# A change to a kernel

A Trainium2 kernel in raw Bass. Each change is traced through the code before it is run; then its result is given, and at the end why.

## The inputs

The reference program's inputs, by name, type and shape:

~~~text
x: float32 [2, 64, 1024]
ctx_4096: float32 [2, 1024, 1024]
L0_xattn_x1_scale: float32 [1]
L0_xattn_x1_zp: float32 [1]
L0_xattn_x2_scale: float32 [1]
L0_xattn_x2_zp: float32 [1]
L0_attn_wq: float32 [1024, 1024]
L0_attn_bq: float32 [1024]
L0_attn_wk: float32 [1024, 256]
L0_attn_bk: float32 [256]
L0_attn_wv: float32 [1024, 256]
L0_attn_bv: float32 [256]
L0_ffn_A: float32 [64, 16, 1024]
L0_ffn_B: float32 [64, 1024, 16]
L0_ffn_Wr: float32 [64, 1024]
L1_xattn_affine_w: float32 [16]
L1_xattn_affine_b: float32 [1]
L1_attn_Wq: float32 [1024, 1024]
L1_attn_Wk: float32 [1024, 256]
L1_attn_Wv: float32 [1024, 256]
L1_attn_Wo: float32 [1024, 1024]
L1_ffn_route_w: float32 [8, 1024]
L1_ffn_A: float32 [8, 16, 1024]
L1_ffn_Bw: float32 [8, 1024, 16]
~~~

## The kernel

This version passes the check below. Parts that the changes do not touch are left out, as marked.

~~~python
from contextlib import ExitStack
import numpy as np
import concourse.bass as bass
from concourse import mybir
F32 = mybir.dt.float32
BF16 = mybir.dt.bfloat16
U32 = mybir.dt.uint32
ALU = mybir.AluOpType
ACT = mybir.ActivationFunctionType
AX = mybir.AxisListType
P = 128
NB = 2
S = 64
D = 1024
KT = D // P
HALF = 512
H, KV, DH = 32, 8, 32
DKV = KV * DH
NPTS = 1024
NN = 16
TILES = NB * NPTS // P
KROWS = 24
FEAT = 56
LO, HI = 128, 8
EXPERTS, RANK = 64, 16
EXP1 = 8
SCALING0 = 2.0
QMAX = 255.0
QMID = 128.0
EPS = 1e-5
ATTN_SCALE = float(1.0 / np.sqrt(np.float32(DH)))
LOWEST = -3.0e38
U8 = mybir.dt.uint8
PAIRS = TILES // 2
PICKS = ((0, 2), (2, 4), (4, 5), (5, 6), (6, 7), (7, 8))
GROUPS = ((0, 8), (8, 12), (12, 14), (14, 16))
LOW_BANK = (7, 4, 5, 3)
NORM_BANK = (4, 2, 2, 2, 2)
MASKED = -1.0e30
NORM_OF = (0, 1, 2, 4, 5)
CHUNKS = tuple((i // 4, 2 * (i % 4), 2) for i in range(7)) + ((1, 6, 1), (1, 7, 1))
C_ID, C_COS, C_SIN, C_MASK, C_IOTA, C_PCOL, C_SELJ, C_SELK = 0, 128, 160, 192, 256, 264, 265, 273
C_ALL = 289
def shape_constants():
# ... lines 45 to 50 left out
    c[:, C_COS:C_COS + DH] = np.tile(np.cos(ang), (1, 2))
# ... lines 52 to 61 left out
def build(nc, A, out):
    with ExitStack() as ctx:
        sems = {}
        def sem(name):
            if name not in sems:
                sems[name] = ctx.enter_context(nc.semaphore(name))
            return sems[name]
        def sb(name, shape, dt=F32):
            return ctx.enter_context(nc.sbuf_tensor(name, shape, dt))
# ... lines 71 to 119 left out
        banks = ctx.enter_context(nc.psum_tensor("banks", [P, 4 * NPTS], F32))
        pair = [banks[:, NPTS * i:NPTS * (i + 1)] for i in range(4)]
        def expert_out(h, i):
            return bank[i + h][:, :].rearrange("p (q i) -> p i q", i=8)
        def dist_buf(t):
            return pair[1 if t in (1, 3, 14) else 0]
        bank = [pair[i // 2][:, (i % 2) * HALF:(i % 2 + 1) * HALF] for i in range(8)]
        c2 = arc[:, :].bitcast(BF16).rearrange("p (b k n) -> p b k n", b=NB, k=KT)
        BT = arc[:, :].rearrange("p (c n) -> p c n", c=KT)
        Wo = arc[:, :].rearrange("p (k n) -> p k n", k=KT)
        AT = ard[:, :].rearrange("p (k n) -> p k n", k=KT)
# ... lines 131 to 141 left out
        def ctx_chunk(i):
            b, k, n = CHUNKS[i]
            return (ard if b else ring)[:, k * D:(k + n) * D]
        bias = bufY[0:1, 0:1536]
        c1T = xnT[:, :].bitcast(BF16).rearrange("p (k b m) -> p k b m", k=KT, b=NB)
# ... lines 147 to 149 left out
        PT = bufX[:, :].rearrange("p (r c m) -> p r c m", r=4, c=4)
        PT_AT = (0, 3, 1, 2)
        def half_of(u):
            return pair[u % 2][:, :].rearrange("p (r m) -> p r m", r=2)[:, :, 256 * (u // 2):256 * (u // 2) + 256]
        BT1 = bperm[:, :]
        permuted = [(are if u < 4 else ring)[:, 1024 * (u % 4):1024 * (u % 4) + 1024] for u in range(8)] + [bperm[:, :]]
        knn_L, knn_R = ([knn_rows[32 * b:32 * b + KROWS, HALF * i:HALF * (i + 1)].bitcast(BF16) for b in range(NB)]
                        for i in range(2))
# ... lines 158 to 162 left out
        FEAT_PAIR = (3, 2)
        w1T = knn_rows[:, 0:KT * (EXP1 + P)].rearrange("p (k n) -> p k n", k=KT)
        def layer_weights(l):
            if l == 0:
                return (lambda k, h: W0[:, k, h * HALF:(h + 1) * HALF], lambda k: W0[:, k, D:D + DKV],
                        lambda k: W0[:, k, D + DKV:D + 2 * DKV])
            return (lambda k, h: Wq1[:, k, h * HALF:(h + 1) * HALF], lambda k: Wkv1[:, k, 0:DKV],
                    lambda k: Wkv1[:, k, DKV:2 * DKV])
        ctx_v = A["ctx_4096"].rearrange("b (k p) n -> b p k n", p=P)
        out_v = out.rearrange("b s d -> (b s) d")
        lo_scratch = nc.dram_tensor("lo_scratch", (NB, P, P), BF16, kind="Internal").ap()
# ... lines 174 to 176 left out
            def load(dst, src, name):
                sp.dma_start(dst, src).then_inc(sem(name), 16)
            for b in range(NB):
                load(pts[:, 0:2, b * 8:b * 8 + 8], A["ctx_4096"][b, 0:2, :].rearrange("c (p i) -> p c i", p=P), "ld_xy")
            def load_ctx(i):
                b, k, n = CHUNKS[i]
                load(ctx_chunk(i).rearrange("p (k n) -> p k n", k=n), ctx_v[b, :, k:k + n, :], f"ld_ctx{i}")
# ... lines 184 to 208 left out
            def low_rows(i):
                t0, t1 = GROUPS[i]
                b, r = t0 // 8, slice((t0 % 8) * NN, (t0 % 8) * NN + (t1 - t0) * NN)
                sp.wait_ge(sem("loT_ready"), i + 1)
                sp.dma_start(lo_scratch[b, r, :], loT[0:(t1 - t0) * NN, i, :]).then_inc(sem("flat_done"), 16)
                sp.wait_ge(sem("flat_done"), 16 * (i + 1))
                sp.wait_ge(sem("prep_filled"), 24 + 8 * b)
                for q in range(t0 // 2, t1 // 2):
                    c = q % 4
                    load(LOb[b][:, 4096 * c:4096 * c + 4096],
                         lo_scratch[b, 32 * c:32 * c + 32, :].rearrange("p n -> (p n)").partition_broadcast(P), f"row_done{q}")
# ... lines 220 to 231 left out
        def _(pe):
            mm, tp = nc.tensor.matmul, nc.tensor.transpose
            def dist(t):
                b, u, n4 = t // 8, (t // 4) % 2, t % 4
                if t % 8 == 0:
                    pe.wait_ge(sem(f"rows_l{b}"), 1)
                    pe.wait_ge(sem(f"rows_r{b}"), 1)
                if t == 14:
                    pe.wait_ge(sem("prep_evac"), 32)
                elif t >= 5:
                    pe.wait_ge(sem("dist_free"), 14 if t == 15 else t)
                elif t >= 2:
                    pe.wait_ge(sem("dist_free"), t - 1)
                q = knn_L[b].rearrange("r (u i n) -> r u n i", u=2, n=4)[:, u, n4, :]
                for h in range(2):
                    m = mm(dist_buf(t)[:, h * HALF:(h + 1) * HALF], q, knn_R[b][:, h * HALF:(h + 1) * HALF],
                           start=True, stop=True)
                m.then_inc(sem("dist_ready"), 1)
            def hold_clock(n, bk, low=0):
                for _ in range(n):
                    mm(bank[bk][low:P, 0:2 * P], idle_pat[:, low:P], idle_pat[:, :], start=True, stop=True)
            def transpose_points(b):
                for i in range(8):
                    m = tp(pair[FEAT_PAIR[b]][0:FEAT, i * P:(i + 1) * P], feat[:, 8 * b + i, :], ident)
                m.then_inc(sem(f"points{b}_filled"), 1)
            def transpose_x(n):
                for h in range(2):
                    pe.wait_ge(sem("xn_ready"), 2 * NORM_OF[n] + h + 1)
                    for k in range(4 * h, 4 * h + 4):
                        m = tp(bank[NORM_BANK[n] + h][:, (k % 4) * P:(k % 4 + 1) * P], xn[:, k * P:(k + 1) * P], ident)
                    m.then_inc(sem("xnT_filled"), 1)
            def prep(g, bk):
# ... lines 264 to 268 left out
                for q in range(4):
                    if g < 16:
                        k, c = 2 * j + q // 2, q % 2
                        src = slot[s][:, c * D + k * P:c * D + (k + 1) * P]
                    else:
                        o = (g % 2) * HALF + q * P
                        src = permuted[(g - 16) // 2][:, o:o + P]
                    m = tp(bank[bk][:, q * P:(q + 1) * P], src, ident)
                m.then_inc(sem("prep_filled"), 1)
            def preps(first, n, banks, at=()):
                for i in range(n):
                    if i in at:
                        dist(at[i])
                    if i >= len(banks):
                        pe.wait_ge(sem("prep_evac"), first + i - len(banks) + 1)
                    prep(first + i, banks[i % len(banks)])
            def transpose_q(l):
                pe.wait_ge(sem("rope_done"), 3 * l + 2)
                for h in range(2):
                    for c in range(4):
                        m = tp(bank[2 + h][:, c * P:(c + 1) * P], bufX[:, (4 * h + c) * P:(4 * h + c + 1) * P], ident)
                    m.then_inc(sem("qT_filled"), 1)
            def transpose_k(l):
                pe.wait_ge(sem("rope_done"), 3 * l + 3)
                for a in range(2):
                    m = tp(bank[6][:, a * P:(a + 1) * P], bufX[:, D + a * P:D + (a + 1) * P], ident)
                m.then_inc(sem("kT_filled"), 1)
            qkv_out = [bank[4], bank[5], bank[6][:, 0:DKV], bank[7][:, 0:DKV]]
            def add_bias(g):
                k0, n = ((0, HALF), (HALF, HALF), (D, DKV), (D + DKV, DKV))[g]
                mm(qkv_out[g], onesr[:, :], bias[:, k0:k0 + n], start=True, stop=False)
            def qkv(l, at):
                wq, wk, wv = layer_weights(l)
                groups = [(lambda k: wq(k, 0), "q_filled", "ld_wq"), (lambda k: wq(k, 1), "q_filled", "ld_wq"),
                          (wk, "k_filled", "ld_wk"), (wv, "qkv_done", "ld_wv")]
                for g, (w, filled, loaded) in enumerate(groups):
                    o = qkv_out[g]
                    pe.wait_ge(sem(loaded), 16 * (l + 1))
                    for k in range(KT):
                        if (g, k) in at:
                            dist(at[g, k])
                        m = mm(o, xnTk[:, k, :], w(k), start=(l == 1 and k == 0), stop=(k == KT - 1))
                    m.then_inc(sem(filled), 1)
            def transpose_low(i):
                t0, t1 = GROUPS[i]
                pe.wait_ge(sem("lo_ready"), i + 1)
                tp(bank[LOW_BANK[i]][0:(t1 - t0) * NN, 0:P], lof[:, t0 * NN:t1 * NN], ident).then_inc(sem("loT_filled"), 1)
            def second_attention():
                wq, wk, wv = layer_weights(1)
                def project(o, w, ks, filled):
                    for k in ks:
                        m = mm(o, xnTk[:, k, :], w(k), start=(k == 0), stop=(k == KT - 1))
                    if ks[-1] == KT - 1:
                        m.then_inc(sem(filled), 1)
                def queries_transposed(a):
                    pe.wait_ge(sem("rope_done"), 5 + a)
                    for c in range(4):
                        m = tp(bank[4 + a][:, c * P:(c + 1) * P], bufX[:, (4 * a + c) * P:(4 * a + c + 1) * P], ident)
                    m.then_inc(sem("qT_filled"), 1)
                def scores(u):
                    a, rp = u // 2, u % 2
                    pe.wait_ge(sem("qkT_ready"), 5 + a)
                    for r2 in range(2):
                        r = 2 * rp + r2
                        for j in range(4):
                            for b in range(NB):
                                m = mm(bank[r][S * b:S * b + S, (4 * a + j) * S:(4 * a + j + 1) * S],
                                       qT[32 * r:32 * r + 32, 4 * a + j, S * b:S * b + S],
                                       kTt[32 * r:32 * r + 32, a, S * b:S * b + S], start=True, stop=True)
                    m.then_inc(sem("scores_filled"), 1)
                def probs_transposed(u):
                    pe.wait_ge(sem("probs_ready"), 4 + u + 1)
                    for c in range(4):
                        o = 256 * (u // 2) + c % 2 * P
                        m = tp(bank[2 * (u % 2) + c // 2][:, o:o + P], bufY[:, u * HALF + c * P:u * HALF + (c + 1) * P], ident)
                    m.then_inc(sem("PT_filled"), 1)
                def values(u):
                    a, rp = u // 2, u % 2
                    pe.wait_ge(sem("v_ready"), 8)
                    pe.wait_ge(sem("PT_ready"), 4 + u + 1)
                    for c in range(4):
                        r, jj = 2 * rp + c // 2, c % 2
                        g = 4 * a + r
                        for dup in range(2):
                            o = 256 * a + (2 * r + jj) * DH
                            for b in range(NB):
                                m = mm(bank[6 + dup][S * b:S * b + S, o:o + DH],
                                       PT[S * dup:S * dup + S, PT_AT[u], c, S * b:S * b + S],
                                       vsb[S * dup:S * dup + S, b, g * DH:(g + 1) * DH], start=True, stop=True)
                    if rp:
                        m.then_inc(sem("attn_filled"), 1)
                def heads_transposed(a):
                    pe.wait_ge(sem("heads_ready"), a + 1)
                    for c in range(4):
                        m = tp(bank[0 if a else 4][:, c * P:(c + 1) * P], xn[:, (4 * a + c) * P:(4 * a + c + 1) * P], ident)
                    m.then_inc(sem("oT_filled"), 1)
                def out_projection(h, cs):
                    for c in cs:
                        m = mm(bank[4 + h][:, :], xnTk[:, c, :], Wo[:, c, h * HALF:(h + 1) * HALF], start=(c == 0), stop=(c == KT - 1))
                    if cs[-1] == KT - 1:
                        m.then_inc(sem("wo_filled"), 1)
                every = range(KT)
                pe.wait_ge(sem("ld_wk"), 32)
                project(bank[6][:, 0:DKV], wk, every, "k_filled")
                pe.wait_ge(sem("ld_wq"), 32)
                project(bank[4], lambda k: wq(k, 0), every, "q_filled")
                pe.wait_ge(sem("ld_wv"), 32)
                project(bank[7][:, 0:DKV], wv, every, "qkv_done")
                pe.wait_ge(sem("rope_done"), 4)
                for a in range(2):
                    m = tp(bank[6][:, 256 + a * P:256 + (a + 1) * P], bufX[:, D + a * P:D + (a + 1) * P], ident)
                m.then_inc(sem("kT_filled"), 1)
                queries_transposed(0)
                project(bank[5], lambda k: wq(k, 1), range(0, 4), "q_filled")
                pe.wait_ge(sem("qkT_ready"), 4)
                scores(0)
                scores(1)
                project(bank[5], lambda k: wq(k, 1), range(4, KT), "q_filled")
                probs_transposed(0)
                probs_transposed(1)
                queries_transposed(1)
                values(0)
                values(1)
                scores(2)
                heads_transposed(0)
                scores(3)
                pe.wait_ge(sem("ld_wo"), 16)
                pe.wait_ge(sem("oT_ready"), 1)
                out_projection(0, range(0, 4))
                probs_transposed(2)
                out_projection(1, range(0, 2))
                probs_transposed(3)
                out_projection(1, range(2, 4))
                values(2)
                values(3)
                heads_transposed(1)
                pe.wait_ge(sem("oT_ready"), 2)
                for h in range(2):
                    out_projection(h, range(4, KT))
            def attention(l, at, prep_a, prep_b):
                qkv(l, at)
                if prep_a:
                    pe.wait_ge(sem("ld_wr"), 16)
                    pe.wait_ge(sem("qk_copied"), 2)
                    for k in range(KT):
                        m = tp(bank[4][:, k * EXPERTS:(k + 1) * EXPERTS], wrraw[:, k * P:(k + 1) * P],
                               ident[0:EXPERTS, 0:EXPERTS])
                    m.then_inc(sem("wrT_filled"), 1)
                    preps(*prep_a, {7: 9})
                    pe.wait_ge(sem("prep_evac"), prep_a[0] + prep_a[1])
                if l == 0:
                    transpose_q(l)
                    transpose_k(l)
                pe.wait_ge(sem("qkT_ready"), 3 * (l + 1))
                def scores(r):
                    for a in range(2):
                        for j in range(4):
                            for b in range(NB):
                                m = mm(bank[2 + r][S * b:S * b + S, (4 * a + j) * S:(4 * a + j + 1) * S],
                                       qT[32 * r:32 * r + 32, 4 * a + j, S * b:S * b + S],
                                       kTt[32 * r:32 * r + 32, a, S * b:S * b + S], start=True, stop=True)
                    m.then_inc(sem("scores_filled"), 1)
                def probs_transposed(r):
                    pe.wait_ge(sem("probs_ready"), 4 * l + r + 1)
                    for c in range(4):
                        m = tp(bank[2 + r][:, c * P:(c + 1) * P], bufY[:, r * HALF + c * P:r * HALF + (c + 1) * P], ident)
                    m.then_inc(sem("PT_filled"), 1)
                for r in range(4):
                    scores(r)
                    hold_clock(3, 6)
                dist(10)
                hold_clock(3, 6)
                pe.wait_ge(sem("v_ready"), 4)
                preps(*prep_b)
                probs_transposed(0)
                pe.wait_ge(sem("prep_evac"), prep_b[0] + prep_b[1])
                pe.wait_ge(sem("v_ready"), 4 * (l + 1))
                for r in range(4):
                    if r < 3:
                        probs_transposed(r + 1)
                    pe.wait_ge(sem("PT_ready"), 4 * l + r + 1)
                    for c in range(4):
                        g = 4 * (c // 2) + r
                        o = (2 * g + c % 2) * DH
                        for dup in range(2):
                            for b in range(NB):
                                m = mm(bank[(2 if r // 2 else 6) + dup][S * b:S * b + S, o:o + DH],
                                       PT[S * dup:S * dup + S, r, c, S * b:S * b + S],
                                       vsb[S * dup:S * dup + S, b, g * DH:(g + 1) * DH], start=True, stop=True)
                    if r % 2:
                        m.then_inc(sem("attn_filled"), 1)
            pe.wait_ge(sem("ones_set"), 1)
            pe.wait_ge(sem("ld_scal"), 64)
            mm(bank[4][:, 0:4], onesr[:, :], scale_row, start=True, stop=True).then_inc(sem("scal_spread"), 1)
            pe.wait_ge(sem("ld_cst"), 16)
            pe.wait_ge(sem("feat_ones"), 3)
            pe.wait_ge(sem("feat_sq"), 2)
            pe.wait_ge(sem("feat_left"), 3)
            pe.wait_ge(sem("feat_right"), 3)
            transpose_points(0)
            dist(0)
            dist(1)
            pe.wait_ge(sem("scal_ready"), 5)
            transpose_x(0)
            dist(2)
            pe.wait_ge(sem("xnT_ready"), 4)
            for b in range(NB):
                for k in range(KT):
                    m = mm(bank[7][:, b:b + 1], c1T[:, k, b, :], c1T[:, k, 1 - b, S * b:S * b + 1], start=(k == 0), stop=(k == KT - 1))
            m.then_inc(sem("xsum_filled"), 1)
            for i, (b, k0, n) in enumerate(CHUNKS):
                if k0 == 0 and b == 1:
                    pe.wait_ge(sem("xsum_read"), NB)
                pe.wait_ge(sem("c2_ready"), i + 1)
                for k in range(k0, k0 + n):
                    for h in range(2):
                        m = mm(bank[4 + 2 * b + h][:, :], c1T[:, k, b, :], c2[:, b, k, h * HALF:(h + 1) * HALF],
                               start=(k == 0), stop=(k == KT - 1))
                if k == KT - 1:
                    m.then_inc(sem("xattn0_filled"), 1)
                if i == 3:
                    dist(3)
            pe.wait_ge(sem("sum0_free"), 1)
            transpose_points(1)
            dist(4)
            pe.wait_ge(sem("dist_free"), 4)
            hold_clock(10, 2)
            pe.wait_ge(sem("ld_bias"), 48)
            pe.wait_ge(sem("rows_l1"), 1)
            pe.wait_ge(sem("rows_r1"), 1)
            add_bias(0)
            add_bias(1)
            hold_clock(10, 2)
            pe.wait_ge(sem("stats_ready"), 2)
            add_bias(2)
            add_bias(3)
            hold_clock(9, 2)
            transpose_x(1)
            pe.wait_ge(sem("xnT_ready"), 6)
            attention(0, {(0, 4): 5, (1, 3): 6, (2, 2): 7, (3, 6): 8}, (0, 8, (2, 3, 5)), (8, 2, (6, 7)))
            preps(10, 6, (4, 5))
            transpose_x(2)
            pe.wait_ge(sem("xnT_ready"), 8)
            pe.wait_ge(sem("prep_evac"), 16)
            for k in range(KT):
                m = mm(bank[6][:, 0:EXPERTS], xnTk[:, k, :], wrT[:, k, :], start=(k == 0), stop=(k == KT - 1))
            m.then_inc(sem("route_filled"), 1)
            for h in range(2):
                for k in range(KT):
                    if h == 0 and k == 4:
                        transpose_low(0)
                    if h == 0 and k == 3:
                        dist(11)
                    if h and k == 6:
                        dist(12)
                    m = mm(bank[4 + h][:, :], xnTk[:, k, :], AT[:, k, h * HALF:(h + 1) * HALF],
                           start=(k == 0), stop=(k == KT - 1))
                m.then_inc(sem("h0_filled"), 1)
            pe.wait_ge(sem("loT_ready"), 1)
            preps(16, 16, (2, 3, 6, 7), {9: 13})
            pe.wait_ge(sem("hg_ready"), 2)
            for h in range(2):
                for c in range(4):
                    m = tp(bank[4 + h][:, c * P:(c + 1) * P], xn[:, (4 * h + c) * P:(4 * h + c + 1) * P], ident)
                m.then_inc(sem("hgT_filled"), 1)
            dist(14)
            pe.wait_ge(sem("loT_ready"), 1)
            pe.wait_ge(sem("hgT_ready"), 2)
            for h in range(2):
                for c in range(KT):
                    if h == 0 and c == 1:
                        transpose_low(1)
                    if h == 0 and c == 3:
                        dist(15)
                    if h and c == 1:
                        transpose_low(2)
                    m = mm(expert_out(h, 6), xnTk[:, c, :], BT[:, c, :].rearrange("p (i q) -> p i q", i=8)[:, :, 64 * h:64 * h + 64],
                           start=(c == 0), stop=(c == KT - 1))
                m.then_inc(sem("ffn0_filled"), 1)
            pe.wait_ge(sem("loT_ready"), 2)
            hold_clock(24, 4)
            pe.wait_ge(sem("xn_ready"), 8)
            pe.wait_ge(sem("wsel_ready"), 1)
            for hi in range(HI):
                m = mm(bank[6][:, 8 * hi:8 * hi + 8], xn[:, hi * LO:(hi + 1) * LO], wsel[:, 24:32], start=True, stop=True)
            m.then_inc(sem("table_filled"), 1)
            transpose_low(3)
            pe.wait_ge(sem("loT_ready"), 3)
            pe.wait_ge(sem("table_ready"), 1)
            R = bufY[:, 0:D].rearrange("p (u m j) -> p u j m", u=2, j=4)
            def rows_transposed(u):
                pe.wait_ge(sem("picked"), len(PICKS) if u else 4)
                for j in range(4):
                    m = tp(bank[4 + u][:, j * P:(j + 1) * P], R[:, u, j, :], ident)
                m.then_inc(sem("mixed_filled"), 1)
            for p in range(PAIRS):
                b = p // 4
                if p == 2:
                    pe.wait_ge(sem("dist_free"), TILES)
                elif p == 3:
                    pe.wait_ge(sem("loT_ready"), 4)
                pe.wait_ge(sem(f"onehot_set{p}"), 1)
                if p >= 4:
                    pe.wait_ge(sem("picked"), 1 if p < 6 else 2)
                for g in (2 * p, 2 * p + 1):
                    if g == 15:
                        rows_transposed(0)
                    for kk in range(NN):
                        blk = (g % 8) * NN + kk
                        for part in range(3):
                            m = mm(bank[(g + 4) % 8][:, kk * 32:(kk + 1) * 32], LOb[b][:, blk * P:(blk + 1) * P],
                                   tpart[:, part, 32 * b:32 * b + 32], start=(part == 0), stop=(part == 2))
                m.then_inc(sem("gather_filled"), 1)
            hold_clock(10, 6)
            rows_transposed(1)
            pe.wait_ge(sem("ld_f1"), 48)
            for h in range(2):
                for k in range(4):
                    m = tp(bank[2 + h][:, k * P:(k + 1) * P], a1raw[:, (4 * h + k) * P:(4 * h + k + 1) * P], ident)
                m.then_inc(sem("f1_filled"), 1)
            pe.wait_ge(sem("perm_ready"), 9)
            for h in range(2):
                for i in range(4):
                    m = tp(bank[6 + h][:, i * P:(i + 1) * P], permuted[8][:, (4 * h + i) * P:(4 * h + i + 1) * P], ident)
                m.then_inc(sem("f1_filled"), 1)
            for k in range(KT):
                m = tp(bank[0][:, k * EXP1:(k + 1) * EXP1], rwraw[:, k * P:(k + 1) * P], ident[0:EXP1, 0:EXP1])
            m.then_inc(sem("f1_filled"), 1)
            hold_clock(8, 1)
            pe.wait_ge(sem("f1_evac"), 2)
            transpose_x(3)
            pe.wait_ge(sem("f1_evac"), 5)
            pe.wait_ge(sem("xnT_ready"), 10)
            second_attention()
            hold_clock(26, 2)
            transpose_x(4)
            pe.wait_ge(sem("xnT_ready"), 12)
            for k in range(KT):
                m = mm(bank[6][:, 0:EXP1 + P], xnTk[:, k, :], w1T[:, k, :], start=(k == 0), stop=(k == KT - 1))
            m.then_inc(sem("h1_filled"), 1)
            hold_clock(12, 2)
            pe.wait_ge(sem("wh_ready"), 1)
            tp(bank[7][:, 0:P], xn[:, 0:P], ident).then_inc(sem("whT_filled"), 1)
            pe.wait_ge(sem("whT_ready"), 1)
            for h in range(2):
                mm(expert_out(h, 4), xnTk[:, 0, :], BT1.rearrange("p (i q) -> p i q", i=8)[:, :, 64 * h:64 * h + 64],
                   start=True, stop=True).then_inc(sem("ffn1_filled"), 1)
        @block.scalar
        def _(act):
            cp = nc.scalar.copy
            def scale_ctx(i):
                act.wait_ge(sem(f"ld_ctx{i}"), 16)
                if i >= 2:
                    act.wait_ge(sem("c2_ready"), i - 1)
                nc.scalar.activation(quant[:, i % 2, 0:CHUNKS[i][2] * D], ctx_chunk(i), ACT.Relu, bias=z2, scale=r2)\
                    .then_inc(sem("ctx_quant"), 1)
            def permute(u):
                if u < 8:
                    if u % 2 == 0:
                        act.wait_ge(sem(f"ld_b{u // 2}"), 16)
                    if u == 4:
                        act.wait_ge(sem("perm_ready"), 4)
                    src = slot[u // 2][:, 1024 * (u % 2):1024 * (u % 2) + 1024].rearrange("p (k i r) -> p i k r", k=8, i=8)
                else:
                    src = b1raw.rearrange("p k i r -> p i k r")
                cp(permuted[u].rearrange("p (i k r) -> p i k r", i=8, k=8), src).then_inc(sem("perm_ready"), 1)
            def evac_preps(first, n, banks):
                for i in range(n):
                    g, bk = first + i, banks[i % len(banks)]
                    act.wait_ge(sem("prep_filled"), g + 1)
                    s, j = (g // 4) % 4, g % 4
                    if g < 16:
                        dst = AT[:, 2 * j:2 * j + 2, 256 * s:256 * s + 256]
                        src = bank[bk][:, :].rearrange("p (k n) -> p k n", k=2)
                    else:
                        dst = BT[:, 2 * s + j // 2, (j % 2) * HALF:(j % 2 + 1) * HALF]
                        src = bank[bk][:, :]
                    cp(dst, src).then_inc(sem("prep_evac"), 1)
            def attention(l, prep_a, prep_b):
                if prep_a:
                    act.wait_ge(sem("wrT_filled"), 1)
                    cp(wrT[:, :, :].rearrange("p k e -> p (k e)"), bank[4][:, :]).then_inc(sem("wrT_ready"), 1)
                    evac_preps(*prep_a)
                def evac_v():
                    act.wait_ge(sem("qkv_done"), l + 1)
                    for b in range(NB):
                        for dup in range(2):
                            cp(vsb[S * dup:S * dup + S, b, :], bank[7][S * b:S * b + S, 0:DKV]).then_inc(sem("v_ready"), 1)
                for h in range(2):
                    act.wait_ge(sem("qT_filled"), 2 * l + h + 1)
                    cp(bufZ[:, h * HALF:(h + 1) * HALF], bank[2 + h][:, :]).then_inc(sem("qkT_ready"), 1)
                act.wait_ge(sem("kT_filled"), l + 1)
                cp(bufZ[:, D:D + 2 * P], bank[6][:, 0:2 * P]).then_inc(sem("qkT_ready"), 1)
                evac_v()
                def exponentials(r):
                    act.wait_ge(sem("scores_shifted"), 4 * l + r + 1)
                    p = bufY[:, r * HALF:(r + 1) * HALF]
                    nc.scalar.activation(p, p, ACT.Exp, scale=ATTN_SCALE).then_inc(sem("probs_ready"), 1)
                def evac_probs(r):
                    act.wait_ge(sem("PT_filled"), 4 * l + r + 1)
                    cp(bufX[:, r * HALF:(r + 1) * HALF], bank[2 + r][:, :]).then_inc(sem("PT_ready"), 1)
                permute(0)
                permute(1)
                exponentials(0)
                exponentials(1)
                evac_preps(*prep_b)
                exponentials(2)
                exponentials(3)
                for r in range(4):
                    evac_probs(r)
            def load(dst, src, name):
                act.dma_start(dst, src).then_inc(sem(name), 16)
            load(cst[:, :], A["consts"], "ld_cst")
            load(x[:, :], A["x"].rearrange("b s d -> (b s) d"), "ld_x")
            for i, n in enumerate(("L0_xattn_x1_scale", "L0_xattn_x1_zp", "L0_xattn_x2_scale", "L0_xattn_x2_zp")):
                load(scale_row[:, i:i + 1], A[n].unsqueeze(0), "ld_scal")
            def evac_points(b, i):
                act.wait_ge(sem(f"points{b}_filled"), 1)
                cp((knn_R if i else knn_L)[b].rearrange("r (p i) -> r p i", i=8),
                   pair[FEAT_PAIR[b]][32 * i:32 * i + KROWS, :].rearrange("r (i p) -> r p i", i=8))\
                    .then_inc(sem(f"rows_{'lr'[i]}{b}"), 1)
            act.wait_ge(sem("parts_ready"), 1)
            for r in range(3):
                cp(feat[:, :, 6 * r:6 * r + 6].rearrange("p m (t c) -> p t c m", t=3), ptp[:, 0:3, 0:2, :])\
                    .then_inc(sem("feat_left"), 1)
            act.wait_ge(sem("scal_ready"), 5)
            evac_points(0, 1)
            scale_ctx(0)
            act.wait_ge(sem("xn_normal"), 2)
            nc.scalar.activation(quant_x, xn[:, :], ACT.Relu, bias=z1, scale=r1).then_inc(sem("x_quant"), 1)
            scale_ctx(1)
            scale_ctx(2)
            act.wait_ge(sem("c1T_ones"), 1)
            for h in range(2):
                act.wait_ge(sem("xnT_filled"), h + 1)
                for b in range(NB):
                    src = bank[NORM_BANK[0] + h][:, :].rearrange("p (k m) -> p k m", k=4)[:, :, S * b:S * b + S]
                    cp(c1T[:, 4 * h:4 * h + 4, b, S * b:S * b + S], src).then_inc(sem("xnT_ready"), 1)
            for i in range(3, 6):
                scale_ctx(i)
            def column_sums(b):
                act.wait_ge(sem("xattn0_filled"), b + 1)
                o, s = S * b, S * (1 - b)
                for h in range(2):
                    nc.scalar.activation(bufX[o:o + S, h * HALF:(h + 1) * HALF], bank[4 + 2 * b + h][s:s + S, :],
                                         ACT.Copy, scale=sc2[s:s + S, 2:3]).then_inc(sem("colsum_ready"), 1)
            column_sums(0)
            for i in range(6, len(CHUNKS)):
                scale_ctx(i)
            column_sums(1)
            evac_points(1, 0)
            evac_points(1, 1)
            def evac_stage(n):
                for h in range(2):
                    act.wait_ge(sem("xnT_filled"), 2 * n + h + 1)
                    cp(xnT[:, h * HALF:(h + 1) * HALF], bank[NORM_BANK[n] + h][:, :]).then_inc(sem("xnT_ready"), 1)
            evac_stage(1)
            for i, (o, n) in enumerate(((0, HALF), (HALF, HALF), (0, DKV))):
                act.wait_ge(sem("k_filled") if i == 2 else sem("q_filled"), 1 if i == 2 else i + 1)
                if i == 2:
                    act.wait_ge(sem("rope_done"), 1)
                cp(xn[:, o:o + n], bank[4 + i][:, 0:n]).then_inc(sem("qk_copied"), 1)
            attention(0, (0, 8, (2, 3, 5)), (8, 2, (6, 7)))
            evac_preps(10, 6, (4, 5))
            evac_stage(2)
            def evac_low(i):
                n = (GROUPS[i][1] - GROUPS[i][0]) * NN
                act.wait_ge(sem("loT_filled"), i + 1)
                cp(loT[0:n, i, :], bank[LOW_BANK[i]][0:n, 0:P]).then_inc(sem("loT_ready"), 1)
            act.wait_ge(sem("route_top"), 1)
            nc.scalar.activation(rt[:, 256:320], rt[:, 0:64], ACT.Exp, bias=rstd[:, 2:3]).then_inc(sem("route_exp"), 1)
            evac_low(0)
            for u in range(2, 8):
                permute(u)
            evac_preps(16, 16, (2, 3, 6, 7))
            for h in range(2):
                act.wait_ge(sem("hgT_filled"), h + 1)
                cp(xnT[:, h * HALF:(h + 1) * HALF], bank[4 + h][:, :]).then_inc(sem("hgT_ready"), 1)
            act.wait_ge(sem("ld_f1"), 48)
            permute(8)
            def onehot(n, q):
                act.wait_ge(sem(f"row_done{q}"), 16)
                a = LOb[q // 4][:, 4096 * (q % 4):4096 * (q % 4) + 4096]
                nc.scalar.activation(a, a, ACT.Square, bias=pcol, scale=-1.0).then_inc(sem("squared"), 1)
                act.wait_ge(sem("squared"), n + 1)
                nc.scalar.activation(a, a, ACT.Relu, bias=1.0, scale=-1.0).then_inc(sem(f"onehot_set{q}"), 1)
            onehot(0, 0)
            evac_low(1)
            onehot(1, 1)
            evac_low(2)
            evac_low(3)
            onehot(2, 6)
            onehot(3, 7)
            act.wait_ge(sem("dist_ready"), TILES)
            for h in range(2):
                act.wait_ge(sem("f1_filled"), h + 1)
                cp(w1T[:, 4 * h:4 * h + 4, EXP1:EXP1 + P], bank[2 + h][:, :].rearrange("p (k n) -> p k n", k=4))\
                    .then_inc(sem("f1_evac"), 1)
            for h in range(2):
                act.wait_ge(sem("f1_filled"), h + 3)
                cp(BT1[:, h * HALF:(h + 1) * HALF], bank[6 + h][:, :]).then_inc(sem("f1_evac"), 1)
            act.wait_ge(sem("f1_filled"), 5)
            cp(w1T[:, :, 0:EXP1], bank[0][:, 0:KT * EXP1].rearrange("p (k n) -> p k n", k=KT)).then_inc(sem("f1_evac"), 1)
            evac_stage(3)
            def queries(a):
                act.wait_ge(sem("qT_filled"), 3 + a)
                cp(bufZ[:, a * HALF:(a + 1) * HALF], bank[4 + a][:, :]).then_inc(sem("qkT_ready"), 1)
            def exponentials(u):
                act.wait_ge(sem("scores_shifted"), 4 + u + 1)
                p = bufY[:, u * HALF:(u + 1) * HALF]
                nc.scalar.activation(p, p, ACT.Exp, scale=ATTN_SCALE).then_inc(sem("probs_ready"), 1)
            def evac_probs(u):
                act.wait_ge(sem("PT_filled"), 4 + u + 1)
                cp(bufX[:, PT_AT[u] * HALF:(PT_AT[u] + 1) * HALF].rearrange("p (r m) -> p r m", r=2),
                   half_of(u)).then_inc(sem("PT_ready"), 1)
            def evac_heads(a):
                act.wait_ge(sem("oT_filled"), a + 1)
                cp(xnT[:, a * HALF:(a + 1) * HALF], bank[0 if a else 4][:, :]).then_inc(sem("oT_ready"), 1)
            act.wait_ge(sem("kT_filled"), 2)
            cp(bufZ[:, D:D + 2 * P], bank[6][:, 256:512]).then_inc(sem("qkT_ready"), 1)
            queries(0)
            act.wait_ge(sem("qkv_done"), 2)
            act.wait_ge(sem("rstd_ready"), 5)
            for b in range(NB):
                for dup in range(2):
                    nc.scalar.activation(vsb[S * dup:S * dup + S, b, :], bank[7][S * b:S * b + S, 0:DKV], ACT.Copy,
                                         scale=rstd[S * b:S * b + S, 0:1]).then_inc(sem("v_ready"), 1)
            exponentials(0)
            exponentials(1)
            evac_probs(0)
            evac_probs(1)
            queries(1)
            evac_heads(0)
            for u in (2, 3):
                exponentials(u)
            for u in (2, 3):
                evac_probs(u)
            evac_heads(1)
            evac_stage(4)
            act.wait_ge(sem("whT_filled"), 1)
            cp(xnTk[:, 0, :], bank[7][:, 0:P]).then_inc(sem("whT_ready"), 1)
        @block.vector
        def _(dve):
            v = nc.vector
            chain = [0]
            def link(ins):
                chain[0] += 1
                ins.then_inc(sem("dve_chain"), 1)
                dve.wait_ge(sem("dve_chain"), chain[0])
            def statistics(h, view=None):
                return v.bn_stats(stats[:, h, :], x[:, h * HALF:(h + 1) * HALF] if view is None else view)
            def centre(n, parts=2):
                v.bn_aggr(mv[:, :], stats[:, 0:parts, :]).then_inc(sem("stats_ready"), 1)
                dve.wait_ge(sem("stats_ready"), n + 1)
                for h in range(2):
                    c = slice(h * HALF, (h + 1) * HALF)
                    v.tensor_scalar(xn[:, c], x[:, c], mv[:, 0:1], None, ALU.subtract).then_inc(sem("xn_ready"), 1)
            def normalise(n, meanwhile=None, parts=2):
                v.bn_aggr(mv[:, :], stats[:, 0:parts, :]).then_inc(sem("stats_ready"), 1)
                if meanwhile:
                    meanwhile()
                dve.wait_ge(sem("rstd_ready"), n + 1)
                for h in range(2):
                    c = slice(h * HALF, (h + 1) * HALF)
                    ins = v.tensor_scalar(xn[:, c], x[:, c], mv[:, 0:1], rstd[:, 0:1], ALU.subtract, ALU.mult)
                    ins.then_inc(sem("xn_ready" if n else "xn_normal"), 1)
                return ins
            def first_max(t):
                dve.wait_ge(sem("dist_ready"), t + 1)
                v.max(v8[:, 0, :], dist_buf(t)).then_inc(sem("max_done"), 1)
            def first_index(t):
                dve.wait_ge(sem("max_done"), 2 * t + 1)
                v.max_index(idx[:, t, 0:8], v8[:, 0, :], dist_buf(t))
            def take_out(t):
                if t:
                    dve.wait_ge(sem("tile_done"), t)
                v.match_replace(knn_d[:, :], v8[:, 0, :], dist_buf(t), LOWEST).then_inc(sem("dist_free"), 1)
            def second_max(t):
                dve.wait_ge(sem("dist_free"), t + 1)
                v.max(v8[:, 1, :], knn_d[:, :]).then_inc(sem("max_done"), 1)
            def second_index(t):
                dve.wait_ge(sem("max_done"), 2 * t + 2)
                v.max_index(idx[:, t, 8:16], v8[:, 1, :], knn_d[:, :]).then_inc(sem("tile_done"), 1)
            def advance(t):
                second_max(t)
                first_max(t + 1)
                second_index(t)
                first_index(t + 1)
                take_out(t + 1)
            def index_parts(i):
                t0, t1 = GROUPS[i]
                c = slice(t0 * NN, t1 * NN)
                ib = idx[:, t0:t1, :].rearrange("p t k -> p (t k)")
                dve.wait_ge(sem("tile_done"), t1)
                v.tensor_scalar(lo_part[:, c], ib, LO - 1, None, ALU.bitwise_and)
                link(v.tensor_scalar(hi_part[:, c], ib, 7, None, ALU.logical_shift_right))
                v.tensor_copy(lof[:, c], lo_part[:, c]).then_inc(sem("lo_ready"), 1)
            def onehot(q):
                b, c = q // 4, q % 4
                dve.wait_ge(sem(f"row_done{q}"), 16)
                a = LOb[b][:, 4096 * c:4096 * c + 4096]
                v.tensor_scalar(a, a, pcol, None, ALU.is_equal).then_inc(sem(f"onehot_set{q}"), 1)
            def rope(src, lo, g):
                hd, nr = DH // 2, src.shape[1] // (g * DH)
                ps = src.rearrange("p (r j d) -> p r j d", j=g, d=DH)
                flat, prod = bufX[:, lo:lo + nr * g * DH], bufZ[:, lo:lo + nr * g * DH]
                dst = flat.rearrange("p (j r d) -> p r j d", j=g, d=DH)
                a = prod.rearrange("p (j r d) -> p r j d", j=g, d=DH)
                def table(t, w):
                    return t.unsqueeze(1).unsqueeze(1).to_broadcast([P, nr, g, w])
                v.tensor_tensor(a, ps, table(rot[:, 0:DH], DH), ALU.mult)
                v.tensor_tensor(dst[:, :, :, 0:hd], ps[:, :, :, hd:DH], table(rot[:, DH:DH + hd], hd), ALU.mult)
                link(v.tensor_tensor(dst[:, :, :, hd:DH], ps[:, :, :, 0:hd], table(rot[:, DH + hd:2 * DH], hd), ALU.mult))
                v.tensor_tensor(flat, flat, prod, ALU.add).then_inc(sem("rope_done"), 1)
            def attention():
# ... lines 884 to 906 left out
                for n in range(2):
# ... lines 908 to 910 left out
                    for u in range(2):
                        b = bank[(2 if n else 6) + u].rearrange("p (a n g d) -> p n a g d", a=2, n=2, g=4)[:, n]
                        for a in range(2):
                            ins = v.tensor_tensor(ov[:, a, :, u, :], b[:, a], rd[:, a, :, u].unsqueeze(2).to_broadcast([P, 4, DH]),
# ... lines 915 to 936 left out
            def quantiser():
                dve.wait_ge(sem("scal_spread"), 1)
                link(v.tensor_copy(scal[:, 0:4], bank[4][:, 0:4]))
                v.reciprocal(sc2[:, 0:1], s1).then_inc(sem("scal_ready"), 1)
                v.reciprocal(sc2[:, 1:2], s2).then_inc(sem("scal_ready"), 1)
                v.tensor_scalar(sc2[:, 2:3], z1, -1.0, QMID, ALU.mult, ALU.add).then_inc(sem("scal_ready"), 1)
                v.tensor_scalar(sc2[:, 3:4], z2, -1.0, QMID, ALU.mult, ALU.add).then_inc(sem("scal_ready"), 1)
                v.tensor_tensor(sc2[:, 4:5], s1, s2, ALU.mult).then_inc(sem("scal_ready"), 1)
                dve.wait_ge(sem("scal_ready"), 5)
# ... lines 946 to 950 left out
            def left_rows():
                dve.wait_ge(sem("points0_filled"), 1)
                v.tensor_copy(knn_L[0].rearrange("r (p i) -> r p i", i=8),
                              pair[FEAT_PAIR[0]][0:KROWS, :].rearrange("r (i p) -> r p i", i=8)).then_inc(sem("rows_l0"), 1)
            normalise(0, left_rows)
            def sums():
                dve.wait_ge(sem("xsum_filled"), 1)
                for b in range(NB):
                    r = slice(S * b, S * b + S)
                    ins = v.scalar_tensor_tensor(out=sc2[r, 6:7], in0=sc2[r, 2:3], scalar=float(D), in1=bank[7][r, b:b + 1],
                                                 op0=ALU.mult, op1=ALU.add)
                    ins.then_inc(sem("xsum_read"), 1)
                dve.wait_ge(sem("xsum_read"), NB)
                link(v.tensor_tensor(sc2[:, 7:8], sc2[:, 6:7], d2, ALU.mult))
# ... lines 965 to 976 left out
            for b in range(NB):
# ... lines 978 to 988 left out
                    dve.wait_ge(sem("colsum_ready"), 2 * b + h + 1)
# ... lines 990 to 998 left out
                if b == 0:
                    ins.then_inc(sem("sum0_free"), 1)
            link(ins)
            normalise(1, lambda: second_max(3))
# ... lines 1003 to 1036 left out
            def gated(h):
                dve.wait_ge(sem("h0_filled"), h + 1)
                if h == 0:
                    dve.wait_ge(sem("xnT_ready"), 8)
                v.tensor_tensor(xn[:, h * HALF:(h + 1) * HALF].rearrange("p (e r) -> p e r", r=RANK),
                                bank[4 + h][:, :].rearrange("p (e r) -> p e r", r=RANK),
                                G[:, 32 * h:32 * h + 32].unsqueeze(2).to_broadcast([P, 32, RANK]), ALU.mult)\
                    .then_inc(sem("hg_ready"), 1)
# ... lines 1045 to 1056 left out
            def mixed_experts(h):
                dve.wait_ge(sem("ffn0_filled"), h + 1)
                xv = x[:, h * HALF:(h + 1) * HALF]
                link(v.scalar_tensor_tensor(out=xv, in0=bank[6 + h][:, :], scalar=sc2[:, 11:12], in1=xv, op0=ALU.mult, op1=ALU.add))
                return statistics(h)
# ... lines 1062 to 1093 left out
            R = bufY[:, 0:D].rearrange("p (u b n k j) -> p u b n k j", u=2, b=NB, n=4, k=NN)
# ... lines 1095 to 1108 left out
            def neighbours(u):
                dve.wait_ge(sem("mixed_filled"), u + 1)
                xs = x[:, :].rearrange("p (j u m) -> p u j m", j=4, u=2)[:, u]
                link(v.scalar_tensor_tensor(out=xs, in0=bank[4 + u][:, :].rearrange("p (j m) -> p j m", j=4), scalar=scal[:, 20:21],
                                            in1=xs, op0=ALU.add, op1=ALU.add))
                return statistics(u, xs)
# ... lines 1115 to 1131 left out
            def shift(u):
                dve.wait_ge(sem("scores_filled"), 4 + u + 1)
                pd = bufY[:, u * HALF:(u + 1) * HALF].rearrange("p (c m) -> p c m", c=8)
                mx = rt[:, 8 * u:8 * u + 8]
                link(v.tensor_tensor(pd.rearrange("p (r j) m -> p r j m", r=2), half_of(u).rearrange("p r (j m) -> p r j m", j=4),
                                     maskb.unsqueeze(1).unsqueeze(1).to_broadcast([P, 2, 4, S]), ALU.add))
                link(v.tensor_reduce(mx, pd, AX.X, ALU.max))
                v.tensor_tensor(pd, pd, mx.unsqueeze(2).to_broadcast([P, 8, S]), ALU.subtract)\
                    .then_inc(sem("scores_shifted"), 1)
            def divide(a):
                for u in (2 * a, 2 * a + 1):
                    dve.wait_ge(sem("probs_ready"), 4 + u + 1)
                    ins = v.tensor_reduce(sden[:, 8 * u:8 * u + 8], bufY[:, u * HALF:(u + 1) * HALF].rearrange("p (c m) -> p c m", c=8),
                                          AX.X, ALU.add)
                link(ins)
                link(v.reciprocal(smx[:, 16 * a:16 * a + 16], sden[:, 16 * a:16 * a + 16]))
                dve.wait_ge(sem("attn_filled"), 3 + a)
                v.tensor_tensor(xn[:, a * HALF:(a + 1) * HALF].rearrange("p (s u d) -> p u s d", s=8, u=2),
                                pair[3][:, :].rearrange("p (u a s d) -> p u a s d", u=2, a=2, s=8)[:, :, a],
                                rden[:, a].unsqueeze(3).to_broadcast([P, 2, 8, DH]), ALU.mult).then_inc(sem("heads_ready"), 1)
# ... lines 1152 to 1196 left out
            def power(n):
                pool.wait_ge(sem("stats_ready"), n + 1)
                g.tensor_scalar(veps[:, :], mv[:, 1:2], EPS, None, ALU.add).then_inc(sem("veps_ready"), 1)
                pool.wait_ge(sem("veps_ready"), n + 1)
                g.tensor_tensor(rstd[:, 0:1], veps[:, :], rstd[:, 1:2], ALU.pow).then_inc(sem("rstd_ready"), 1)
# ... lines 1202 to 1220 left out
                def table(t, w):
                    return t.unsqueeze(1).unsqueeze(1).to_broadcast([P, nr, g, w])
# ... lines 1223 to 1231 left out
            def high_masks(i):
                t0, t1 = GROUPS[i]
                c, n = slice(t0 * NN, t1 * NN), (t1 - t0) * NN
                pool.wait_ge(sem("lo_ready"), i + 1)
                g.tensor_copy(hif[:, c], hi_part[:, c]).then_inc(sem("hi_float"), 1)
                pool.wait_ge(sem("hi_float"), i + 1)
                for h in range(HI):
                    g.tensor_scalar(hi_mask[:, c, h], hif[:, c], float(h), None, ALU.is_equal).then_inc(sem("hi_mask_set"), 1)
# ... lines 1240 to 1246 left out
_INS = ["x", "ctx_4096", "L0_xattn_x1_scale", "L0_xattn_x1_zp", "L0_xattn_x2_scale", "L0_xattn_x2_zp",
# ... lines 1248 to 1250 left out
def kernel(**inputs):
# ... lines 1252 to 1255 left out
    for name in _INS + ["consts"]:
        a = shape_constants() if name == "consts" else np.ascontiguousarray(inputs[name])
        arrays[f"in_{name}"] = a
        args[name] = nc.dram_tensor(f"in_{name}", a.shape, mybir.dt.from_np(a.dtype), kind="ExternalInput").ap()
    out = nc.dram_tensor("out", (NB, S, D), F32, kind="ExternalOutput").ap()
# ... lines 1261 to 1264 left out
~~~

## The check

Each version is built for the chip and then run in the instruction-level simulator with its race detector on. The run must end, and the outputs must be finite and agree with the reference within bounds. A version can fail by a data race, a semaphore race, a deadlock, NaN or inf, wrong values, a read of memory that it has not written, or a refusal by the build. The simulator fills memory that was never written with NaN and refuses most reads of bytes that still belong to an earlier tile.

## Change 1, to the kernel above

~~~diff
--- before.py
+++ after.py
@@ -417,8 +417,10 @@
                     preps(*prep_a, {7: 9})
                     pe.wait_ge(sem("prep_evac"), prep_a[0] + prep_a[1])
                 if l == 0:
+                    hold_clock(5, 5)
                     transpose_q(l)
                     transpose_k(l)
+                    hold_clock(6, 5)
                 pe.wait_ge(sem("qkT_ready"), 3 * (l + 1))
                 def scores(r):
                     for a in range(2):
@@ -435,7 +437,7 @@
                     m.then_inc(sem("PT_filled"), 1)
                 for r in range(4):
                     scores(r)
-                    hold_clock(3, 6)
+                    hold_clock(4, 6)
                 dist(10)
                 hold_clock(3, 6)
                 pe.wait_ge(sem("v_ready"), 4)
@@ -446,6 +448,8 @@
                 for r in range(4):
                     if r < 3:
                         probs_transposed(r + 1)
+                    if r < 3:
+                        hold_clock(4, 2 if r else 6)
                     pe.wait_ge(sem("PT_ready"), 4 * l + r + 1)
                     for c in range(4):
                         g = 4 * (c // 2) + r
@@ -488,9 +492,12 @@
                     m.then_inc(sem("xattn0_filled"), 1)
                 if i == 3:
                     dist(3)
+                if i == 5:
+                    hold_clock(12, 5)
             pe.wait_ge(sem("sum0_free"), 1)
             transpose_points(1)
             dist(4)
+            hold_clock(12, 5)
             pe.wait_ge(sem("dist_free"), 4)
             hold_clock(10, 2)
             pe.wait_ge(sem("ld_bias"), 48)
@@ -579,7 +586,7 @@
                             m = mm(bank[(g + 4) % 8][:, kk * 32:(kk + 1) * 32], LOb[b][:, blk * P:(blk + 1) * P],
                                    tpart[:, part, 32 * b:32 * b + 32], start=(part == 0), stop=(part == 2))
                 m.then_inc(sem("gather_filled"), 1)
-            hold_clock(10, 6)
+            hold_clock(34, 6)
             rows_transposed(1)
             pe.wait_ge(sem("ld_f1"), 48)
             for h in range(2):
~~~

### Trace

1. Hunks in order.
 - Attention, `l == 0`: `hold_clock(5, 5)` before `transpose_q` and `hold_clock(6, 5)` after `transpose_k`. Each idle matmul writes bank 5, columns 0:256, all 128 partitions, and takes no wait.
 - Scores loop: 3 becomes 4 idle matmuls in bank 6.
 - Values loop: for r = 0, 1, 2, four idle matmuls, in bank 6 at r = 0 and bank 2 at r = 1, 2.
 - Context loop: after chunk i = 5, twelve into bank 5.
 - After `dist(4)`: twelve into bank 5.
 - After the gather: 10 becomes 34 in bank 6.
 No semaphore, shape or operand kind is new; `idle_pat` is already the source of other holds.

2. Does the first pair overwrite live data in bank 5? It held q half 1, and PE passed `pe.wait_ge(sem("qk_copied"), 2)` before the preps. Those preps used banks (2, 3, 5). `pe.wait_ge(sem("prep_evac"), prep_a[0] + prep_a[1])` waits for 8, so all eight are copied out. `transpose_q` writes banks 2 and 3, `transpose_k` bank 6. The next writer of bank 5 is `scores(3)` at `bank[2 + r]`, later on the same in-order PE stream. Both holds are harmless.

3. Scores loop: bank 6 last held kT, and `pe.wait_ge(sem("qkT_ready"), 3 * (l + 1))` gives 3, the third being ACT's copy of `bank[6]`. V sits in bank 7. The extra matmul adds no new bank.

4. Values loop, by hand.
 - r = 0: bank 6 carried a prep; the wait for `prep_evac` 10 precedes the loop, and the values of r = 0 are written after the hold.
 - r = 1: bank 2 held the transposed probabilities of r = 0. PE waited `PT_ready` ≥ 1 in trip 0, and `evac_probs(0)` increments it after reading `bank[2 + r]`.
 - r = 2: the values go to `bank[(2 if r // 2 else 6) + dup]`, so trips 0 and 1 filled banks 6 and 7 only; bank 2 has no values yet.
 - r = 3 has no hold, so the r = 2 results survive.
 DVE's first read (n = 0) is banks 6 and 7, untouched by the bank 2 holds.

5. Context loop. CHUNKS 0 to 3 are b = 0, ending at k = 7, with outputs in `bank[4 + 2 * b + h]` = banks 4 and 5. At i = 3, `xattn0_filled` becomes 1. ACT then reads them in `column_sums(0)`: `bank[4 + 2 * b + h][s:s + S, :]`, h = 1 being bank 5. On ACT this stands after `for i in range(3, 6): scale_ctx(i)`. Does PE's path to i = 5 include that read? Its waits are `dist_free` 2 in `dist(3)`, `xsum_read` 2 at i = 4, and `c2_ready` 5 and 6. The only printed ACT work that chunk 5 needs is `scale_ctx(5)`, queued before `column_sums(0)`. The producer of `c2_ready` is left out, so a hidden order through it cannot be excluded. The printed lines show none: `sum0_free` is waited for only after the loop. This is a strong suspicion, with columns 0:256 of unread sums at stake.

6. After `dist(4)`. PE issues `transpose_points(1)`, which writes `pair[FEAT_PAIR[b]]`. FEAT_PAIR[1] = 2, so pair 2, banks 4 and 5: i = 0..3 in bank 4, i = 4..7 in bank 5. The last transpose increments `points1_filled`. ACT waits for it in `evac_points(1, 0)` and `evac_points(1, 1)`, which read `pair[FEAT_PAIR[b]][32 * i:32 * i + KROWS, :]`, both banks, then increment `rows_l1` and `rows_r1`.
 Meanwhile PE runs `dist(4)`. With t = 4, `t % 8` is not 0, so no rows wait; it waits `dist_free` ≥ 3, from DVE's `take_out(2)`, and writes pair 0. Then the new `hold_clock(12, 5)` writes bank 5, columns 0:256.

7. Does anything between order ACT's reads before it? The waits on `rows_l1` and `rows_r1` stand below, after `dist_free` 4 and the bank 2 hold. `dist_free` 3 concerns tile 2 of b = 0 and cannot depend on points of b = 1. The reads cannot start before `points1_filled`, and PE waits for nothing that follows from them. The pair is unordered on every schedule. It is also a same bank and quadrant access by TensorE and ScalarE, which the Trainium skill's PSUM page calls a collision that hardware does not arbitrate. If the hold lands first, rows for points i = 4, 5 (bank 5 columns 0:256) become idle products.

8. Last hunk: bank 6 was last used by g = 10 ((10 + 4) % 8 = 6), pair 5. `rows_transposed(0)` waits `picked` 4, and PICKS[3] = (5, 6) is that pair. The pick body is partly left out, but the bank and place are unchanged and only the count grows.

9. Ranking: step 5's hold comes first in the run and likely races; step 7's race is certain from the printed lines. Both are PE writes to bank 5 against unordered ACT reads, so wrong values would come only behind the detector's report. The forecast is a data race in bank 5.

Verdict before the run: it fails with a data race (chance of passing: 3 in 100).

### Result

The version failed with a data race.

~~~text
PsumBankConflict: PSUM bank conflict (core 0): PE WRITE(banks) and the earlier DVE READ(banks) both use PSUM bank 5, partitions 0-31, and nothing orders them: the earlier instruction is DVE instruction #39 and engine PE is only synchronized with DVE instructions through #36.
Prior Instruction I-2391 : DVE TensorScalarPtr wait:S[colsum_ready]>=2 out=[dt.float32@bufX_set+1536:[[2048, 64], [1, 512]]] in=[dt.float32@banks_set+2560:[[4096, 64], [1, 512]], dt.float32@sc2_set+7:[[16, 64], [1, 1]], dt.float32@bufX_set+512:[[2048, 64], [1, 512]]] op0=AluOpType.add reverse0=False op1=AluOpType.add reverse1=False apply_transpose=False is_tensor_scalar_addr=False is_scalar_tensor_tensor=True is_tensor_tensor_scan=False negate_second_output=False  update:S[sum0_free]++1
Current Instruction I-215 :  PE Matmult out=[dt.float32@banks_set+2560:[[4096, 128], [1, 256]]] in=[dt.bfloat16@cst_set:[[578, 128], [1, 256]], dt.bfloat16@cst_set:[[578, 128], [1, 128]]] start_tensor_calc=True stop_tensor_calc=True tile_size=(128, 128) tile_position=(0, 0) 
~~~

## Trying a fix

Step 5 found this hold; the reported reader is DVE #39 at offset 2560 (bank 5), incrementing `sum0_free`, while PE covers only #36. Holds need banks already drained: bank 6 after chunk 3, before its sums start; bank 5 after `sum0_free`, before `transpose_points(1)`, which also mends step 7.

~~~diff
--- before.py
+++ after.py
@@ -493,10 +493,9 @@
                 if i == 3:
                     dist(3)
-                if i == 5:
-                    hold_clock(12, 5)
+                    hold_clock(12, 6)
             pe.wait_ge(sem("sum0_free"), 1)
+            hold_clock(12, 5)
             transpose_points(1)
             dist(4)
-            hold_clock(12, 5)
             pe.wait_ge(sem("dist_free"), 4)
             hold_clock(10, 2)
~~~

`dist(0)` waited for `rows_l0` and `rows_r0`, so bank 6 is drained at i = 3, and chunk 4 overwrites it with `start=True`. `sum0_free` follows the reads of bank 5 by DVE and, through `colsum_ready`, by ACT; the transposes then overwrite the idle products. No wait or count changes, so no deadlock is added. The other holds follow waits that cover their banks. The main risk is a left-out reader of bank 6. Chance of passing: 93 in 100.

The patched version passed the check.

The pass (not run on a chip) confirms that no race remains in the run as patched. Both holds keep their twelve matmuls, and no wait is added. Given up are their places: the first no longer fills the gap between chunks 5 and 6, the second no longer follows `dist(4)`, and `transpose_points(1)` now queues behind it. No run tested either move alone, and none reported the race of step 7.

## Why change 1 failed

The deciding rule is that PE may not write a PSUM bank and quadrant until every earlier access there by another engine is ordered before the write; the Trainium skill's PSUM page gives it by bank and quadrant, not by address. In the passing kernel `pe.wait_ge(sem("sum0_free"), 1)` stood before `transpose_points(1)`, the next PE write to the bank.

A chip can be harmed. TensorE and VectorE on one bank and quadrant at once raise `PSUM_COLLISION` with wrong reads, and a hold that lands first destroys sums (not run).

The trace in hindsight. Step 5 decided it: right hold, right bank, and a wait that comes only after the loop. It named only ACT's `column_sums(0)` as reader, and step 9 repeats this in "against unordered ACT reads". The reported read is DVE's, on partitions 0-63, while ACT's source for b = 0 is partitions 64-127. Whether that ACT read was also unordered is not shown.

Step 5's doubt about a hidden order through `c2_ready`, whose producer is left out, is settled for the DVE read: the run found none.

Step 7's second fault, the hold after `dist(4)` against `evac_points(1, …)`, follows from the printed code but was not reached. In the patched version that hold comes before `transpose_points(1)` on PE, so the points are written over the idle products and ACT reads them afterwards.

To carry over. When filler matmuls are added, list every earlier read or write by another engine in the PSUM bank and quadrants that they write, and check that each is ordered before the filler by a wait on PE, directly or through another engine. Check also that no result still needed there is overwritten.
